# A change to a kernel

A Trainium2 kernel in Tile for eight cores. Each change is traced through the code before it is run; then its result is given, and at the end why.

## The inputs

From the reference program:

~~~python
kernel_name = 'mk_macaron_d1_jaxref_r8_68ff08'
_drawn_inputs = setup_float32
def setup_float32(seed: int=0):
    np.random.seed(seed)
    _w = jnp.asarray
    def _L0_attn_setup():
        import jax, jax.numpy as jnp
        import numpy as np
        D_MODEL = 128
        N_HEADS = 16
        D_K = D_MODEL // N_HEADS
        THETA = 10000.0
        def _rope(x, pos):
            half = D_K // 2
            inv_freq = THETA ** (-jnp.arange(0, half, dtype=jnp.float32) * 2.0 / D_K)
            ang = pos[:, None].astype(jnp.float32) * inv_freq[None, :]
            cos, sin = (jnp.cos(ang), jnp.sin(ang))
            x1, x2 = (x[..., 0::2], x[..., 1::2])
            r1 = x1 * cos - x2 * sin
            r2 = x1 * sin + x2 * cos
            out = jnp.stack([r1, r2], axis=-1).reshape(x.shape)
            return out
        key = jax.random.key(0)
        ks = jax.random.split(key, 5)
        b, s = (4, 256)
        sc = 1.0 / np.sqrt(D_MODEL)
        return {'x': jax.random.normal(ks[0], (b, s, D_MODEL), dtype=jnp.float32), 'Wq': jax.random.normal(ks[1], (D_MODEL, D_MODEL), dtype=jnp.float32) * sc, 'Wk': jax.random.normal(ks[2], (D_MODEL, D_MODEL), dtype=jnp.float32) * sc, 'Wv': jax.random.normal(ks[3], (D_MODEL, D_MODEL), dtype=jnp.float32) * sc, 'Wo': jax.random.normal(ks[4], (D_MODEL, D_MODEL), dtype=jnp.float32) * sc}
    _L0_attn_in = _L0_attn_setup()
    def _L0_ffn_setup():
        import jax, jax.numpy as jnp
        import numpy as np
        B, S, D, F, E = (4, 256, 128, 512, 8)
        LN_EPS = 1e-05
        key = jax.random.key(0)
        ks = jax.random.split(key, 6)
        sc = 0.02
        return {'x': jax.random.normal(ks[0], (B, S, D), dtype=jnp.float32), 'Wr': jax.random.normal(ks[1], (D, E), dtype=jnp.float32) * sc, 'br': jnp.zeros((E,), jnp.float32), 'ln_g': jnp.ones((D,), jnp.float32), 'ln_b': jnp.zeros((D,), jnp.float32), 'W1': jax.random.normal(ks[2], (E, D, F), dtype=jnp.float32) * sc, 'b1': jnp.zeros((E, F), jnp.float32), 'W2': jax.random.normal(ks[3], (E, F, D), dtype=jnp.float32) * sc, 'b2': jnp.zeros((E, D), jnp.float32)}
    _L0_ffn_in = _L0_ffn_setup()
    _d = {'L0_attn_x': _L0_attn_in['x'], 'L0_attn_Wq': _L0_attn_in['Wq'], 'L0_attn_Wk': _L0_attn_in['Wk'], 'L0_attn_Wv': _L0_attn_in['Wv'], 'L0_attn_Wo': _L0_attn_in['Wo'], 'L0_ffn_Wr': _L0_ffn_in['Wr'], 'L0_ffn_br': _L0_ffn_in['br'], 'L0_ffn_ln_g': _L0_ffn_in['ln_g'], 'L0_ffn_ln_b': _L0_ffn_in['ln_b'], 'L0_ffn_W1': _L0_ffn_in['W1'], 'L0_ffn_b1': _L0_ffn_in['b1'], 'L0_ffn_W2': _L0_ffn_in['W2'], 'L0_ffn_b2': _L0_ffn_in['b2']}
    _x0 = _d['L0_attn_x']
    _d['L0_attn_x'] = jax.random.normal(jax.random.fold_in(jax.random.key(0), 1), (4, 1024, 128), dtype=_x0.dtype)
    del _x0
    return _d
def setup_float32(seed=0):
    import zlib
    import numpy as np
    out = dict(_drawn_inputs(seed))
    spreads = {'L0_ffn_br': (0.0, 0.381),
     'L0_ffn_ln_g': (1.0, 0.6),
     'L0_ffn_ln_b': (0.0, 0.8),
     'L0_ffn_b1': (0.0, 0.8),
     'L0_ffn_b2': (0.0, 0.452)}
    factors = {'L0_ffn_Wr': 2.753, 'L0_ffn_W1': 4.869, 'L0_ffn_W2': 3.81}
    for name, (base, spread) in spreads.items():
        noise = np.random.default_rng([zlib.crc32(name.encode()), seed]).standard_normal(out[name].shape)
        drawn = base * np.exp(spread * noise) if base else spread * noise
        out[name] = jnp.asarray(drawn.astype(out[name].dtype))
    for name, factor in factors.items():
        out[name] = (out[name] * factor).astype(out[name].dtype)
    return out
def setup_inputs():
    return {k: jnp.asarray(v).astype(jnp.bfloat16) for k, v in setup_float32(0).items()}
~~~

## The kernel

This version passes the check below. Parts that the changes do not touch are left out, as marked.

~~~python
import numpy as np
import ml_dtypes
import concourse.bass as bass
import concourse.tile as tile
from concourse import mybir
from concourse.replica_groups import get_cc_xor_peer_info
BF = mybir.dt.bfloat16
F32 = mybir.dt.float32
I32 = mybir.dt.int32
A = mybir.AluOpType
F = mybir.ActivationFunctionType
X = mybir.AxisListType.X
ET = mybir.EngineType
POOL = ET.Pool
EPS = 1e-5
E = 8
NEG = -1.0e30
SCALE = 1.0 / float(np.sqrt(8.0))
SAFE = 60.0
def input_shard_spec():
    return {"L0_attn_x": (("core_a", "core_b"), None, None)}
def _tables():
    ident = np.eye(128, dtype=np.float32)
    p = np.arange(128)
    desc = np.tile(8.0 - np.arange(8, dtype=np.float32)[None, :], (128, 1))
    hblk = (p[:, None] // 8 == np.arange(16)[None, :]).astype(np.float32)
    cf = np.concatenate([ident, ident - 1.0 / 128.0, desc, hblk], axis=1)
    m8 = (((p // 8) % 8)[:, None] == np.arange(8)[None, :]).astype(np.float32)
    m8 = np.repeat(m8[:, :, None], 64, axis=2).reshape(128, 512)
    cb = np.concatenate([ident, m8], axis=1).astype(ml_dtypes.bfloat16)
    sel = np.zeros((8, 8, 128), np.float32)
    for e in range(8):
        sel[e, e, :] = 1.0
    sel = sel.reshape(8, 1024).astype(ml_dtypes.bfloat16)
    inv = 10000.0 ** (-np.arange(4, dtype=np.float64) * 2.0 / 8.0)
    core = np.zeros((2, 128, 1088), np.float32)
    freq = inv[(p % 8) // 2]
    kk = np.arange(64)
    for c in range(2):
        pos = (np.arange(8)[:, None] * 128 + c * 64 + np.arange(64)[None, :]).reshape(-1)
        ang = freq[:, None] * pos[None, :]
        core[c, :, 0:512] = np.cos(ang)
        core[c, :, 512:1024] = np.sin(ang)
        core[c, 0:64, 1024:1088] = np.where(kk[:, None] <= kk[None, :], 0.0, NEG)
        core[c, 64:128, 1024:1088] = 0.0 if c else NEG
    return cf, cb, sel, core.astype(ml_dtypes.bfloat16)
def _peer(arm, r_to):
    me = arm.logical
    tgt = me - me % 8 + r_to
    return get_cc_xor_peer_info(me, me ^ tgt, node_id_4=arm.node_id_4)
INF = float("inf")
def _merge(streams, fill, t0=0.0):
    t = t0
    live = []
    for g in streams:
        live.append([g, next(g)])
    while live:
        best, bready = None, INF
        for ent in live:
            r = ent[1][0]
            r = r() if callable(r) else r
            if r <= t:
                best = ent
                break
            if r < bready:
                bready, best = r, ent
        else:
            assert bready < INF, "all streams blocked"
            fill(bready - t)
# ... lines 70 to 75 left out
        except StopIteration:
            live.remove(best)
    return t
def kernel(tc, ins, outs):
    nc = tc.nc
# ... lines 81 to 83 left out
    cf_d = nc.inline_tensor(cf_np, name="cf_tab")
    cb_d = nc.inline_tensor(cb_np, name="cb_tab")
    sel_d = nc.inline_tensor(sel_np, name="sel_tab")
    core_d = nc.inline_tensor(core_np, name="core_tab")
    PS = bass.MemoryType.PSUM
    with (
        tc.tile_pool(name="const", bufs=1) as cp,
        tc.tile_pool(name="work", bufs=2) as wp,
        tc.tile_pool(name="pp", bufs=12) as ppool,
        tc.tile_pool(name="psS", bufs=2, space=PS) as psS,
        tc.tile_pool(name="psO", bufs=1, space=PS) as psO,
        tc.tile_pool(name="psM", bufs=3, space=PS) as psM,
    ):
        pid = nc.sync.partition_id()
        cpar = nc.sync.snap(pid % 2)
        xv = x_in[0, :, :].rearrange("(t h c j) d -> c h j t d", t=4, h=2, c=2)
        xall = cp.tile([128, 4, 128], BF, name="xall")
        warm = cp.tile([128, 1], F32, name="warm")
        nc.vector.memset(warm[:], 0.0)
        for h in range(2):
            nc.sync.dma_start(out=xall[64 * h : 64 * h + 64, :, :], in_=xv[bass.ds(cpar, 1), h].rearrange("o j t d -> (o j) t d"))
        cb = cp.tile([128, 640], BF, name="cb")
        nc.scalar.dma_start(out=cb[:, 0:128], in_=cb_d[:, 0:128])
        wr_b = cp.tile([128, 8], BF, name="wr_b")
        nc.scalar.dma_start(out=wr_b[:], in_=ins["L0_ffn_Wr"][:, :])
        cf = cp.tile([128, 280], F32, name="cf")
        nc.scalar.dma_start(out=cf[:], in_=cf_d[:, :])
        warm2 = cp.tile([128, 1], F32, name="warm2")
        nc.scalar.activation(warm2[:], warm[:], F.Exp)
        sel = cp.tile([128, 1024], BF, name="sel")
        nc.gpsimd.memset(sel[:], 0.0)
        gb_b = cp.tile([128, 2], BF, name="gb_b")
        nc.gpsimd.dma_start(out=gb_b[:, 0:1], in_=ins["L0_ffn_ln_g"][:].rearrange("(p o) -> p o", o=1))
        nc.gpsimd.dma_start(out=gb_b[:, 1:2], in_=ins["L0_ffn_ln_b"][:].rearrange("(p o) -> p o", o=1))
        br_b = cp.tile([128, 8], BF, name="br_b")
        nc.gpsimd.dma_start(out=br_b[:], in_=ins["L0_ffn_br"][:].partition_broadcast(128))
        nc.gpsimd.dma_start(out=sel[0:8, :], in_=sel_d[:, :])
        b1r = cp.tile([128, 512], BF, name="b1r")
        nc.gpsimd.memset(b1r[:], 0.0)
        b2r = cp.tile([8, 128], BF, name="b2r")
        dum = cp.tile([128, 512], BF, name="dum")
        nc.vector.memset(dum[:], 0.0)
        nc.gpsimd.dma_start(out=b1r[0:8, :], in_=ins["L0_ffn_b1"][:, :])
        nc.gpsimd.dma_start(out=b2r[:], in_=ins["L0_ffn_b2"][:, :])
        w1 = []
        for q in range(4):
            a = cp.tile([128, 2, 512], BF, name=f"w1_{q}")
            nc.sync.dma_start(out=a[:], in_=ins["L0_ffn_W1"][2 * q : 2 * q + 2, :, :].rearrange("e d f -> d e f"))
            w1.append(a)
        w2t = [cp.tile([128, 4, 4, 128], BF, name=f"w2_{q}") for q in range(2)]
        wqkvo = cp.tile([128, 4, 128], BF, name="wqkvo")
        for i, nm in enumerate(("Wq", "Wk", "Wv", "Wo")):
            nc.sync.dma_start(out=wqkvo[:, i, :], in_=ins["L0_attn_" + nm][:, :])
        for q in range(2):
            nc.sync.dma_start(
                out=w2t[q][:], in_=ins["L0_ffn_W2"][4 * q : 4 * q + 4, :, :].rearrange("e (p c) d -> p e c d", c=4)
            )
        ct = cp.tile([128, 1088], BF, name="ct")
        nc.sync.dma_start(out=ct[:], in_=core_d[bass.ds(cpar, 1), :, :].rearrange("o p f -> (o p) f"))
        nc.sync.dma_start(out=cb[:, 128:640], in_=cb_d[:, 128:640])
        identf = cf[:, 0:128]
        cmat = cf[:, 128:256]
        desc8 = cf[:, 256:264]
        hblk = cf[:, 264:280]
        identb = cb[:, 0:128]
        m8 = cb[:, 128:640].rearrange("p (j q) -> p j q", j=8)
        cmask = ct[:, 1024:1088]
        nhalf = cp.tile([128, 8], F32, name="nhalf")
        nc.vector.memset(nhalf[:], -0.5)
        one4 = cp.tile([128, 1], F32, name="one4")
        nc.vector.memset(one4[:], 1.0)
        powd = cp.tile([128, 1], F32, name="powd")
        nc.gpsimd.tensor_tensor(out=powd[:], in0=one4[:], in1=nhalf[:, 0:1], op=A.pow)
        ln2 = cp.tile([128, 1], F32, name="ln2")
        nc.vector.memset(ln2[:], float(np.log(2.0)))
        QK = [cp.tile([128, 3, 128], BF, name=f"QK{t}") for t in range(4)]
        V = [cp.tile([128, 2, 16, 9], BF, name=f"V{t}") for t in range(4)]
        G = [cp.tile([128, 8, 128], BF, name=f"G{t}") for t in range(4)]
        x1 = [cp.tile([128, 128], F32, name=f"x1_{t}") for t in range(4)]
        x2 = [cp.tile([128, 128], F32, name=f"x2_{t}") for t in range(4)]
# ... lines 164 to 166 left out
        wr = cp.tile([128, 8], F32, name="wr")
        nc.scalar.copy(wr[:], wr_b[:])
        gb = cp.tile([128, 2], F32, name="gb")
        nc.scalar.copy(gb[:], gb_b[:])
        br = cp.tile([128, 8], F32, name="br")
        nc.scalar.copy(br[:], br_b[:])
        def dummy(n):
            dp = psO.tile([128, 512], F32, name="dp", tag="o")
            for _ in range(n):
                nc.tensor.matmul(dp[:], lhsT=dum[:, 0:128], rhs=dum[:], start=True, stop=True)
        def bankM():
            return psM.tile([128, 512], F32, name="bm", tag="m")
        def router(lps, sc, nt):
            small = lambda nm: wp.tile([128, nt, 8], F32, name=nm, tag=f"{nm}{nt}")
            bc = lambda ap: ap.unsqueeze(2).to_broadcast([128, nt, 8])
            L2 = small("L2")
            val = small("val")
            ex = small("ex")
            ex2 = small("ex2")
            m2 = wp.tile([128, nt], F32, name="m2", tag=f"m2{nt}")
            mx = wp.tile([128, nt], F32, name="mx", tag=f"mx{nt}")
            ssum = wp.tile([128, nt], F32, name="ssum", tag=f"ssum{nt}")
            rs = wp.tile([128, nt], F32, name="rs", tag=f"rs{nt}")
            oh = wp.tile([128, nt, 8], BF, name="oh", tag=f"oh{nt}")
            ghb = wp.tile([128, nt, 8], BF, name="ghb", tag=f"ghb{nt}")
            ohg = small("ohg")
            if nt == 1:
                nc.vector.scalar_tensor_tensor(out=L2[:, 0, :], in0=lps[:, 0, :], scalar=sc, in1=br[:], op0=A.mult, op1=A.add)
                nc.vector.reduce_max(out=mx[:], in_=L2[:], axis=X)
                nc.vector.scalar_tensor_tensor(out=val[:, 0, :], in0=L2[:, 0, :], scalar=mx[:], in1=desc8, op0=A.is_equal, op1=A.mult)
                nc.vector.reduce_max(out=m2[:], in_=val[:], axis=X)
                nc.vector.tensor_scalar(out=oh[:, 0, :], in0=val[:, 0, :], scalar1=m2[:], scalar2=None, op0=A.is_equal)
            else:
                L = small("L")
                nc.vector.tensor_tensor(out=L[:], in0=lps, in1=bc(sc), op=A.mult)
                nc.vector.tensor_tensor(out=L2[:], in0=L[:], in1=br[:].unsqueeze(1).to_broadcast([128, nt, 8]), op=A.add)
                nc.vector.reduce_max(out=mx[:], in_=L2[:], axis=X)
# ... lines 204 to 208 left out
            def gate():
                nc.gpsimd.tensor_tensor(out=ex[:], in0=L2[:], in1=bc(mx[:]), op=A.subtract)
                nc.scalar.activation(ex2[:], ex[:], F.Exp, bias=ln2[:])
                nc.vector.reduce_sum(out=ssum[:], in_=ex2[:], axis=X)
                nc.vector.reciprocal(out=rs[:], in_=ssum[:])
                nc.vector.tensor_tensor(out=ohg[:], in0=oh[:], in1=bc(rs[:]), op=A.mult)
                nc.gpsimd.tensor_tensor(out=ghb[:], in0=oh[:], in1=bc(rs[:]), op=A.mult)
                return ohg
            def gate_t(gT):
                gp = psM.tile([8, 512], BF, name="gtp", tag="m")
                for i in range(nt):
                    nc.tensor.transpose(gp[:, i * 128 : i * 128 + 128], ghb[:, i, :], identb)
                nc.vector.tensor_copy(out=gT, in_=gp[:, 0 : nt * 128])
            return oh, gate, gate_t
        ev = {}
        def at_ev(*names):
            return lambda: max(ev.get(n, INF) for n in names)
        def layers(nt, ohT, gT, xm_of, ohg_of, finish, hpool, act, pre=None, gate_t=None):
            N = nt * 128
            per = 512 // N
            if hpool is psS:
                hb = psS.tile([128, 4, N], F32, name="hps", tag="S")
                hv = [hb[:, c, :] for c in range(4)]
            else:
                bks = [bankM() for _ in range(4 // per)]
                hv = [bks[c // per][:, (c % per) * N : (c % per) * N + N] for c in range(4)]
            u = N * 0.0005
            yield (0.0, 4 * u)
            for c in range(4):
                nc.tensor.matmul(hv[c], lhsT=b1r[:, c::4], rhs=ohT, start=(c % per == 0), stop=False, skip_group_check=True)
            for e in range(8):
                if pre is not None:
                    yield from pre(e)
                if e == 6 and gate_t is not None:
                    yield (0.0, 0.1 * nt)
                    gate_t()
                t = yield (0.0, 4 * u)
                for c in range(4):
                    nc.tensor.matmul(hv[c], lhsT=w1[e // 2][:, e % 2, c::4], rhs=xm_of(e), start=False, stop=(e == 7), skip_group_check=True)
            hs = wp.tile([128, 4, N], BF, name="hs", tag=f"hs{nt}")
            for k in range(4 // per):
                src = hv[k * per].rearrange("p n -> p n") if per == 1 else None
                if hpool is psS:
                    src = hb[:, k * per : k * per + per, :]
                else:
                    src = bks[k][:].rearrange("p (c n) -> p c n", c=per)
                if act and k % 2 == 0:
                    nc.scalar.activation(hs[:, k * per : k * per + per, :], src, F.Relu)
                else:
                    nc.vector.tensor_scalar(out=hs[:, k * per : k * per + per, :], in0=src, scalar1=0.0, scalar2=None, op0=A.max)
            rdy = t + 4 * u + (1.0 if act or nt == 1 else 1.6)
            for i in range(nt):
                sl = slice(i * 128, i * 128 + 128)
                ysel = wp.tile([128, 8, 128], BF, name="ysel")
                for hf in range(2):
                    yp = None
                    for c in range(4):
                        t = yield (rdy, 0.26)
                        if c == 0:
                            yp = bankM()
                        nc.tensor.matmul(yp[:], lhsT=hs[:, c, sl], rhs=w2t[hf][:, :, c, :], start=(c == 0), stop=(c == 3))
                    nc.vector.tensor_tensor(
                        out=ysel[:, 4 * hf : 4 * hf + 4, :], in0=yp[:].rearrange("p (e d) -> p e d", e=4),
                        in1=ohg_of(i)[:, 4 * hf : 4 * hf + 4].unsqueeze(2).to_broadcast([128, 4, 128]), op=A.mult,
                    )
                t = yield (t + 1.2, 0.6)
                yb = bankM()[:, 0:128]
                nc.tensor.matmul(yb, lhsT=gT[:, sl], rhs=b2r[:], start=True, stop=False)
                for e in range(8):
                    nc.tensor.matmul(yb, lhsT=identb, rhs=ysel[:, e, :], start=False, stop=(e == 7))
                finish(i, yb, t + 0.6)
        xm1 = cp.tile([128, 8, 512], BF, name="xm1")
        ohT1 = cp.tile([128, 512], BF, name="ohT1")
        nc.vector.memset(ohT1[:], 0.0)
        ohT2 = cp.tile([128, 2, 256], BF, name="ohT2")
        nc.gpsimd.memset(ohT2[:], 0.0)
        gT1 = cp.tile([8, 512], BF, name="gT1")
        def front():
# ... lines 287 to 289 left out
            wrc = cp.tile([128, 2, 8], BF, name="wrc")
            nc.scalar.copy(wrc[:, 0, :], wps[:, 0:8])
            xtp = psS.tile([128, 4, 128], BF, name="xtp", tag="S")
            for i in range(4):
                nc.tensor.transpose(xtp[:, i, :], xall[:, i, :], identb)
            xT = cp.tile([128, 512], BF, name="xT")
            nc.scalar.copy(xT[:], xtp[:].rearrange("p a b -> p (a b)"))
            mv = wp.tile([128, 4, 2], F32, name="mv4")
            ab = wp.tile([128, 2, 4], F32, name="ab4")
            rr = wp.tile([128, 2, 4], F32, name="rr4")
            sts = wp.tile([128, 4, 6], F32, name="st4")
# ... lines 301 to 316 left out
            nb = wp.tile([128, 4], F32, name="nb4")
            nc.gpsimd.tensor_tensor(out=nb[:], in0=mv[:, :, 0], in1=rr[:, 1, :], op=A.mult)
            nbn = wp.tile([128, 4], F32, name="nbn4")
            nc.gpsimd.tensor_scalar(out=nbn[:], in0=nb[:], scalar1=-1.0, scalar2=None, op0=A.mult)
            zc = cp.tile([128, 4, 128], BF, name="zc")
# ... lines 322 to 327 left out
            otp = psM.tile([8, 4, 128], BF, name="otp", tag="m")
# ... lines 329 to 331 left out
            xnT = cp.tile([128, 512], BF, name="xnT4")
            ztp = psS.tile([128, 4, 128], BF, name="ztp", tag="S")
# ... lines 334 to 338 left out
            mk = cp.tile([128, 4, 512], BF, name="mk4")
            def masks(e):
                if e == 0:
                    for k in range(3):
                        yield from mask1(k)
                elif e + 2 < 8:
                    yield from mask1(e + 2)
            def mask1(e):
                yield (0.0, 0.3)
                mp = bankM()
                nc.tensor.matmul(mp[:], lhsT=sel[:, e * 128 : e * 128 + 128], rhs=ohT1[:], start=True, stop=True)
                if e % 2 == 0:
                    nc.vector.tensor_tensor(out=xm1[:, e, :], in0=mp[:], in1=xnT[:], op=A.mult)
                else:
                    nc.scalar.copy(mk[:, e // 2, :], mp[:])
                    nc.vector.tensor_tensor(out=xm1[:, e, :], in0=mk[:, e // 2, :], in1=xnT[:], op=A.mult)
            return gate, masks, lambda: gate_t(gT1[:])
        wT = cp.tile([128, 5, 128], BF, name="wT")
        woT = [cp.tile([64, 2, 128], BF, name=f"woT{h}") for h in range(2)]
        def prep_w():
            t = yield (1.0, 0.4)
            pw = psM.tile([128, 4, 128], BF, name="pw", tag="m")
            for i in range(3):
                nc.tensor.transpose(pw[:, i, :], wqkvo[:, i, :], identb)
            for i, dst in ((0, 0), (1, 1), (2, 4)):
                nc.scalar.copy(wT[:, dst, :], pw[:, i, :])
            for i in range(2):
                sv = pw[:, i, :].rearrange("p (i two) -> p i two", two=2)
                dv = wT[:, 2 + i, :].rearrange("p (i two) -> p i two", two=2)
                nc.scalar.mul(dv[:, :, 0], sv[:, :, 1], -1.0)
                nc.scalar.copy(dv[:, :, 1], sv[:, :, 0])
            wop = cp.tile([128, 2, 64], BF, name="wop")
            wov = wqkvo[:, 3, :].rearrange("p (j two d) -> p two j d", two=2, d=8)
            for par in range(2):
                nc.scalar.copy(wop[:, par, :].rearrange("p (j d) -> p j d", d=8), wov[:, par])
            t = yield (t + 1.8, 0.2)
            pw2 = psM.tile([64, 2, 128], BF, name="pw2", tag="m")
            for par in range(2):
                nc.tensor.transpose(pw2[:, par, :], wop[:, par, :], identb)
            nc.scalar.copy(woT[0][:], pw2[:])
            nc.scalar.copy(woT[1][:], pw2[:])
            ev["w"] = t + 1.0
        def qkv(t):
            now = yield (at_ev(("x1", t), "w"), 0.0)
            st = wp.tile([128, 6], F32, name="st")
            nc.vector.bn_stats(out=st[:], in_=x1[t][:])
            mv = wp.tile([128, 2], F32, name="mvq")
            nc.vector.bn_aggr(out=mv[:], in_=st[:])
            ab = wp.tile([128, 1], F32, name="ab2")
            nc.vector.tensor_scalar(out=ab[:], in0=mv[:, 1:2], scalar1=EPS, scalar2=None, op0=A.add)
            rr = wp.tile([128, 1], F32, name="rr2")
            nc.gpsimd.tensor_tensor(out=rr[:], in0=ab[:], in1=nhalf[:, 0:1], op=A.pow)
            xa = wp.tile([128, 128], BF, name="xa")
            nc.vector.tensor_scalar(out=xa[:], in0=x1[t][:], scalar1=mv[:, 0:1], scalar2=rr[:, 0:1], op0=A.subtract, op1=A.mult)
            now = yield (now + 1.5, 0.1)
            xps = psM.tile([128, 128], BF, name="xps", tag="m")
            nc.tensor.transpose(xps[:], xa[:], identb)
            xaT = wp.tile([128, 128], BF, name="xaT")
            nc.scalar.copy(xaT[:], xps[:])
            now = yield (now + 0.6, 0.45)
            qk = psM.tile([128, 4, 128], F32, name="qk", tag="m")
            for i in range(4):
                nc.tensor.matmul(qk[:, i, :], lhsT=wT[:, i, :], rhs=xaT[:], start=True, stop=True)
            vp = psM.tile([64, 2, 128], F32, name="vp", tag="m")
            for hb in range(2):
                nc.tensor.matmul(vp[:, hb, :], lhsT=xaT[:, 64 * hb : 64 * hb + 64], rhs=wT[:, 4, :], start=True, stop=True)
            t1 = wp.tile([128, 2, 128], F32, name="t1")
            t2 = wp.tile([128, 2, 128], F32, name="t2")
            cos = ct[:, t * 128 : t * 128 + 128].unsqueeze(1).to_broadcast([128, 2, 128])
            sin = ct[:, 512 + t * 128 : 640 + t * 128].unsqueeze(1).to_broadcast([128, 2, 128])
            nc.vector.tensor_tensor(out=t1[:], in0=qk[:, 0:2, :], in1=cos, op=A.mult)
            nc.vector.tensor_tensor(out=t2[:], in0=qk[:, 2:4, :], in1=sin, op=A.mult)
            nc.vector.tensor_tensor(out=QK[t][:, 0:2, :], in0=t1[:], in1=t2[:], op=A.add)
            nc.scalar.copy(V[t][0:64, :, :, 0:8], vp[:].rearrange("p s (h d) -> p s h d", d=8))
            for arm in tc.SwitchCoreId([POOL], n=128):
                pi = _peer(arm, (arm.logical % 8) ^ 1)
                kw = dict(remote_sem=cc.sems[t], pid=pi.peer_pid, routing_id=pi.peer_routing_id, dma_engine_mask=pi.peer_dma_mask)
                cc.remote_dma(QK[t][:, 2, :], QK[t][:, 1, :], **kw)
                cc.remote_dma(V[t][64:128], V[t][0:64], **kw)
            ev["own", t] = now + 0.45 + 1.5
            ev["kv", t] = now + 0.45 + 1.6 + 2.5
        mxs = cp.tile([16, 4, 3], F32, name="mxs")
        hblkb = cp.tile([128, 16], BF, name="hblkb")
        nc.scalar.copy(hblkb[:], hblk)
        def norms(t, a, b, now):
            sq = wp.tile([128, b - a, 128], BF, name="sq", tag=f"sq{b - a}")
            nc.vector.tensor_tensor(out=sq[:], in0=QK[t][:, a:b, :], in1=QK[t][:, a:b, :], op=A.mult)
            now = yield (now + 0.4, 0.07 * (b - a))
            nps = bankM()[0:16, 0 : 128 * (b - a)].rearrange("p (a b) -> p a b", a=b - a)
            nc.tensor.matmul(nps, lhsT=hblkb[:], rhs=sq[:], start=True, stop=True)
            nc.vector.tensor_reduce(out=mxs[:, t, a:b], in_=nps, axis=X, op=A.max)
            return now
        def guard(half):
            for t in (2 * half, 2 * half + 1):
                now = yield (at_ev(("own", t)), 0.0)
                now = yield from norms(t, 0, 2, now)
            for t in (2 * half, 2 * half + 1):
                now = yield (at_ev(("kv", t)), 0.0)
                cc.wait_inc(cc.sems[t], 32, acquire=[QK[t][:, 2, :], V[t][64:128]])
                now = yield from norms(t, 2, 3, now)
            km = wp.tile([16, 2, 1], F32, name="km")
            nc.vector.tensor_reduce(out=km[:, 0, :], in_=mxs[:, 0 : 2 * half + 2, 1:3], axis=mybir.AxisListType.XY, op=A.max)
            nc.vector.tensor_reduce(out=km[:, 1, :], in_=mxs[:, 2 * half : 2 * half + 2, 0], axis=X, op=A.max)
            pr = wp.tile([16, 1], F32, name="pr")
            nc.vector.tensor_tensor(out=pr[:], in0=km[:, 0, :], in1=km[:, 1, :], op=A.mult)
            now = yield (now + 1.0, 0.05)
            bp = bankM()
            nc.tensor.matmul(bp[0:1, 0:16], lhsT=pr[:], rhs=cf[0:16, 0:16], start=True, stop=True)
            bm_ = wp.tile([1, 1], F32, name="bmx")
            nc.vector.reduce_max(out=bm_[:], in_=bp[0:1, 0:16], axis=X)
            fl = wp.tile([1, 1], I32, name="fl")
            nc.vector.tensor_scalar(out=fl[:], in0=bm_[:], scalar1=(SAFE / SCALE) ** 2, scalar2=None, op0=A.is_gt)
            yield (now + 0.6, 0.8)
            v = nc.values_load(fl[0:1, 0:1], min_val=0, max_val=1)
            with tc.If(v > 0):
                true_max(half)
        def build_bq(s, eng):
            t, hb = s // 2, s % 2
            bq = wp.tile([128, 8, 64], BF, name="bq", bufs=4)
            eng.tensor_tensor(
                out=bq[:], in0=QK[t][:, 0, 64 * hb : 64 * hb + 64].unsqueeze(1).to_broadcast([128, 8, 64]), in1=m8, op=A.mult
            )
            return bq
        def op_view(ob, hb):
            return ob[:, 144 * hb : 144 * hb + 144].rearrange("p (j v) -> p j v", v=18)
        def normalise(ob):
            at = wp.tile([128, 2, 8, 8], BF, name="at")
            rz = wp.tile([128, 2, 8], F32, name="rz")
            ov = ob[:, 0:288].rearrange("p (s j v) -> p s j v", s=2, v=18)
            for par in range(2):
                ps_ = slice(64 * par, 64 * par + 64)
                nc.vector.reciprocal(out=rz[ps_, :, :], in_=ov[ps_, :, :, 9 * par + 8])
                nc.vector.tensor_tensor(
                    out=at[ps_, :, :, :], in0=ov[ps_, :, :, 9 * par : 9 * par + 8], in1=rz[ps_, :, :].unsqueeze(3).to_broadcast([64, 2, 8, 8]), op=A.mult
                )
            return at
        def proj_t(ob, at):
            aps = ob[0:64, 288:416].bitcast(BF).rearrange("p (s q) -> p s q", s=2)
            for hb in range(2):
                nc.tensor.transpose(aps[:, hb, :], at[:, hb].rearrange("p j d -> p (j d)"), identb)
            aT = wp.tile([64, 2, 128], BF, name="aT")
            nc.vector.tensor_copy(out=aT[:], in_=aps)
            return aT
        def proj_o(ob, aT, w):
            wps = ob[:, 0:128]
            for hb in range(2):
                hs_ = slice(64 * hb, 64 * hb + 64)
                for par in range(2):
                    nc.tensor.matmul(wps[hs_, :], lhsT=aT[:, hb, 64 * par : 64 * par + 64], rhs=w[:, par, :], start=(par == 0), stop=(par == 1), skip_group_check=True)
            return wps
        def true_max(half):
            cm2 = wp.tile([128, 128], BF, name="cm2")
            nc.vector.tensor_copy(out=cm2[:].rearrange("p (a q) -> p a q", a=2), in_=cmask.unsqueeze(1).to_broadcast([128, 2, 64]))
            slots = range(4 * half, 4 * half + 4)
            bqz = cp.tile([128, 4, 16, 64], BF, name=f"bqz{half}")
            osb = cp.tile([128, 4, 8, 18], F32, name=f"osb{half}")
            nc.vector.memset(bqz[:], 0.0)
            for k, s in enumerate(slots):
                qs = QK[s // 2][:, 0, 64 * (s % 2) : 64 * (s % 2) + 64]
                for g in range(2):
                    gs = slice(64 * g, 64 * g + 64)
                    nc.vector.tensor_tensor(
                        out=bqz[gs, k, 8 * g : 8 * g + 8, :], in0=qs[gs].unsqueeze(1).to_broadcast([64, 8, 64]), in1=m8[gs], op=A.mult
                    )
            with tc.For_i(0, 8) as j:
                for k, s in enumerate(slots):
                    n = (s + 1) * 128
                    sp = psS.tile([128, 1024], F32, name="slp", tag="S")
                    lq = bqz[:, k, bass.ds(j * 2, 2), :].rearrange("p a q -> p (a q)")
                    for kt in range(s + 1):
                        if kt == s:
                            nc.tensor.matmul(sp[:, s * 128 : n], lhsT=cm2[:], rhs=identb, start=True, stop=False, skip_group_check=True)
                        for o in range(2):
                            nc.tensor.matmul(
                                sp[:, kt * 128 + o * 64 : kt * 128 + o * 64 + 64], lhsT=lq,
                                rhs=QK[kt // 2][:, 1 + o, 64 * (kt % 2) : 64 * (kt % 2) + 64],
                                start=(kt != s), stop=True, skip_group_check=True,
                            )
                    mx = wp.tile([128, 1], F32, name="smx")
                    nc.vector.reduce_max(out=mx[:], in_=sp[:, 0:n], axis=X)
                    nm = wp.tile([128, 1], F32, name="snm")
                    nc.vector.tensor_scalar(out=nm[:], in0=mx[:], scalar1=-SCALE, scalar2=None, op0=A.mult)
                    pe = wp.tile([128, 1024], BF, name="spe", bufs=1)
                    nc.scalar.activation(pe[:, 0:n], sp[:, 0:n], F.Exp, scale=SCALE, bias=nm[:])
                    acc = (psS if half else psO).tile([128, 512], F32, name="acc", tag="S" if half else "o")
                    for kt in range(s + 1):
                        tp = psM.tile([128, 128], BF, name="stp", tag="m")
                        nc.tensor.transpose(tp[:], pe[:, kt * 128 : kt * 128 + 128], identb)
                        pT = wp.tile([128, 128], BF, name="spT")
                        nc.vector.tensor_copy(out=pT[:], in_=tp[:])
                        nc.tensor.matmul(
                            acc[:, 0:18], lhsT=pT[:], rhs=V[kt // 2][:, kt % 2, bass.ds(j * 2, 2), :],
                            start=(kt == 0), stop=(kt == s), skip_group_check=True,
                        )
                    nc.vector.tensor_copy(out=osb[:, k, bass.ds(j, 1), :], in_=acc[:, 0:18].unsqueeze(1))
            for i, t in enumerate((2 * half, 2 * half + 1)):
                ob = (psS if half else psO).tile([128, 512], F32, name="obt", tag="S" if half else "o")
                at = normalise(osb[:, 2 * i : 2 * i + 2].rearrange("p s j v -> p (s j v)"))
                wps = proj_o(ob, proj_t(ob, at), woT[half])
                nc.vector.tensor_tensor(out=x1[t][:], in0=wps, in1=x1[t][:], op=A.add)
            for t in (2 * half, 2 * half + 1):
                nc.vector.memset(QK[t][:, 0, :], 0.0)
            nc.vector.memset(woT[half][:], 0.0)
        ob_of = {}
        def attention(half):
            units = [(s, kt) for s in range(4 * half, 4 * half + 4) for kt in range(s + 1)]
            bqs = {}
            pts = {}
            eend = {}
            ns = npv = 0
            act = 0.0
            now = yield (at_ev(("guard", half)), 0.0)
            bqt = {}
            for k, s in enumerate(range(4 * half, 4 * half + 4)):
                e0 = nc.vector if k == 0 else nc.gpsimd
                bqs[s] = build_bq(s, e0)
                bqt[s] = now + (0.6 if k == 0 else 1.4 * k)
            n = len(units)
            def rs():
                if ns >= n or ns >= npv + 10:
                    return INF
                r = bqt[units[ns][0]]
                return max(r, eend[ns - 2] + 0.05) if ns >= 2 else r
            def rp():
                if npv >= ns:
                    return INF
                s, kt = units[npv]
                r = eend[npv] + 0.1
                if kt == 0 and s % 2 == 0 and s > 0:
                    r = max(r, ev.get(("ob", s // 2 - 1), INF))
                return r
            while npv < n:
                nxt_s = rs() <= rp()
                now = yield ((lambda: min(rs(), rp())), 0.3 if nxt_s else 0.24)
                if rs() <= now:
                    s, kt = units[ns]
                    tk, hk = kt // 2, kt % 2
                    sp = psS.tile([128, 2, 512], F32, name="sp", tag="S")
                    for g in range(2):
                        if kt == s:
                            nc.tensor.matmul(
                                sp[:, g, :], lhsT=identb, rhs=cmask.unsqueeze(1).to_broadcast([128, 8, 64]), start=True, stop=False, skip_group_check=True
                            )
                    for g in range(2):
                        for o in range(2):
                            nc.tensor.matmul(
                                sp[64 * o : 64 * o + 64, g, :],
                                lhsT=QK[tk][64 * g : 64 * g + 64, 1 + o, 64 * hk : 64 * hk + 64],
                                rhs=bqs[s][64 * g : 64 * g + 64, :, :],
                                start=(kt != s), stop=True, skip_group_check=True,
                            )
                    pt = ppool.tile([128, 16, 64], BF, name="pt")
# ... lines 591 to 595 left out
                else:
                    s, kt = units[npv]
                    tk, hk, t = kt // 2, kt % 2, s // 2
                    if kt == 0 and s % 2 == 0:
                        ob_of[t] = psO.tile([128, 512], F32, name="ob", tag="o")
# ... lines 601 to 610 left out
        def fin_att(t):
            now = yield (at_ev(("pv", t)), 0.0)
            ob = ob_of[t]
            at = normalise(ob)
            now = yield (now + 1.0, 0.15)
            aT = proj_t(ob, at)
            now = yield (now + 0.55, 0.2)
            wps = proj_o(ob, aT, woT[t // 2])
            nc.vector.tensor_tensor(out=x2[t][:], in0=wps, in1=x1[t][:], op=A.add)
            ev["ob", t] = now + 0.6
            ev["x2", t] = now + 0.6
        def moe2(tiles):
            nt = len(tiles)
            N = 128 * nt
            now = yield (at_ev(*[("x2", t) for t in tiles]), 0.0)
            mv = wp.tile([128, nt, 2], F32, name="mv", tag=f"mv{nt}")
            for i, tt in enumerate(tiles):
                st = wp.tile([128, 6], F32, name="st")
                nc.vector.bn_stats(out=st[:], in_=x2[tt][:])
                nc.vector.bn_aggr(out=mv[:, i, :], in_=st[:])
            ab = wp.tile([128, 2, nt], F32, name="ab", tag=f"ab{nt}")
            nc.vector.tensor_scalar(out=ab[:, 0, :], in0=mv[:, :, 1], scalar1=1.0 + EPS, scalar2=EPS * EPS, op0=A.mult, op1=A.add)
            nc.vector.tensor_scalar(out=ab[:, 1, :], in0=mv[:, :, 1], scalar1=EPS, scalar2=None, op0=A.add)
            rr = wp.tile([128, 2, nt], F32, name="rr", tag=f"rr{nt}")
            nc.gpsimd.tensor_tensor(out=rr[:], in0=ab[:], in1=nhalf[:, 0 : 2 * nt].rearrange("p (a b) -> p a b", a=2), op=A.pow)
            z = wp.tile([128, nt, 128], F32, name="z", tag=f"z{nt}")
# ... lines 637 to 640 left out
            sA = wp.tile([128, nt], F32, name="sA", tag=f"sA{nt}")
            nc.gpsimd.tensor_tensor(out=sA[:], in0=rr[:, 1, :], in1=ab[:, 0, :], op=A.mult)
            sB = wp.tile([128, nt], F32, name="sB", tag=f"sB{nt}")
# ... lines 644 to 648 left out
            zT = wp.tile([128, N], F32, name="zT", tag=f"zT{nt}")
            nc.vector.tensor_copy(out=zT[:], in_=zps[:, 0:N])
            xnT = wp.tile([128, N], BF, name="xnT", tag=f"xnT{nt}")
# ... lines 652 to 658 left out
            otp = psM.tile([8, 512], BF, name="otp", tag="m")
# ... lines 660 to 663 left out
            gT = wp.tile([8, N], BF, name="gT", tag=f"gT{nt}")
            ohg = gate()
            xm = wp.tile([128, 8, N], BF, name="xm", tag=f"xm{nt}", bufs=1 if nt > 1 else 2)
# ... lines 667 to 684 left out
            def finish(i, yb, te):
                t = tiles[i]
                nc.vector.tensor_tensor(out=G[t][:, 0, :], in0=yb, in1=x2[t][:], op=A.add)
                gather(t)
            yield from layers(nt, ohT, gT[:], lambda e: xm[:, e, :], lambda i: ohg[:, i, :], finish, psM, False, masks, lambda: gate_t(gT[:]))
        def gather(t):
            for arm in tc.SwitchCoreId([POOL], n=128):
                me = arm.logical % 8
                if me == 0:
                    tot = 0
                    for r in range(1, 8):
                        a = get_cc_xor_peer_info(arm.logical + r, r, node_id_4=arm.node_id_4)
                        tot += bin(a.peer_dma_mask).count("1")
                    cc.wait_inc(cc.sems[4 + t], tot, acquire=[G[t][:, 1:8, :]])
                else:
                    pi = _peer(arm, 0)
                    cc.remote_dma(
                        G[t][:, me, :], G[t][:, 0, :], remote_sem=cc.sems[4 + t],
                        pid=pi.peer_pid, routing_id=pi.peer_routing_id, dma_engine_mask=pi.peer_dma_mask,
                    )
            ov = out[:, :, :].rearrange("b (t h c j) d -> t h c j b d", t=4, h=2, c=2)
            for h in range(2):
                for c in range(2):
                    nc.sync.dma_start(out=ov[t, h, c], in_=G[t][64 * h : 64 * h + 64, c::2, :])
        shared = [QK[t][:, 2, :] for t in range(4)] + [V[t][64:128] for t in range(4)] + [G[t][:, 1:8, :] for t in range(4)]
        with tc.collective(replica_groups=[list(range(8))], shared_outs=shared, sems=8) as cc:
            def fin1(half):
                def f(i, yb, te):
                    t = 2 * half + i
                    nc.vector.tensor_tensor(out=x1[t][:], in0=yb, in1=xall[:, t, :], op=A.add)
                    ev["x1", t] = te + 0.4
                return f
            with tc.manual_schedule(engines={ET.PE, ET.DVE, ET.Activation}):
                gate1, masks1, gt1 = front()
            with tc.manual_schedule(engines={ET.PE, ET.Activation}):
                ohg1 = gate1()
                A_, B_ = slice(0, 256), slice(256, 512)
                def m1b():
                    yield (0.0, 0.0)
                    yield from layers(2, ohT1[:, B_], gT1[:, B_], lambda e: xm1[:, e, B_], lambda i: ohg1[:, 2 + i, :], fin1(1), psS, True)
                def guards():
                    yield from guard(0)
                    ev["guard", 0] = 0.0
                    yield from guard(1)
                    ev["guard", 1] = 0.0
                def moe2s():
                    yield from moe2([0, 1])
                    yield from moe2([2])
                    yield from moe2([3])
                def fill(gap):
                    if ("kv", 0) not in ev and gap > 0.5:
                        dummy(int(gap / 0.3))
                _merge([
                    attention(0), attention(1), fin_att(0), fin_att(1), fin_att(2), fin_att(3), guards(),
                    qkv(0), qkv(1), qkv(2), qkv(3),
                    layers(2, ohT1[:, A_], gT1[:, A_], lambda e: xm1[:, e, A_], lambda i: ohg1[:, i, :], fin1(0), psS, True, masks1, gt1),
                    prep_w(), m1b(), moe2s(),
                ], fill)
~~~

## The check

Each version is built for the chip and then run in the instruction-level simulator with its race detector on. The run must end, and the outputs must be finite and agree with the reference within bounds. A version can fail by a data race, a semaphore race, a deadlock, NaN or inf, wrong values, a read of memory that it has not written, or a refusal by the build. The simulator fills memory that was never written with NaN and refuses most reads of bytes that still belong to an earlier tile. Tile gives a tile its slot at its first write; tiles of one tag take their slots in the order in which the code first writes them, while other ready work may be reordered; a deadlock over slots is found when the kernel is built.

## Change 1, to the kernel above

~~~diff
--- before.py
+++ after.py
@@ -27,7 +27,7 @@
     cf = np.concatenate([ident, ident - 1.0 / 128.0, desc, hblk], axis=1)
     m8 = (((p // 8) % 8)[:, None] == np.arange(8)[None, :]).astype(np.float32)
     m8 = np.repeat(m8[:, :, None], 64, axis=2).reshape(128, 512)
-    cb = np.concatenate([ident, m8], axis=1).astype(ml_dtypes.bfloat16)
+    cb = np.concatenate([ident, m8, hblk @ hblk.T], axis=1).astype(ml_dtypes.bfloat16)
     sel = np.zeros((8, 8, 128), np.float32)
     for e in range(8):
         sel[e, e, :] = 1.0
@@ -102,7 +102,7 @@
         nc.vector.memset(warm[:], 0.0)
         for h in range(2):
             nc.sync.dma_start(out=xall[64 * h : 64 * h + 64, :, :], in_=xv[bass.ds(cpar, 1), h].rearrange("o j t d -> (o j) t d"))
-        cb = cp.tile([128, 640], BF, name="cb")
+        cb = cp.tile([128, 768], BF, name="cb")
         nc.scalar.dma_start(out=cb[:, 0:128], in_=cb_d[:, 0:128])
         wr_b = cp.tile([128, 8], BF, name="wr_b")
         nc.scalar.dma_start(out=wr_b[:], in_=ins["L0_ffn_Wr"][:, :])
@@ -140,7 +140,7 @@
             )
         ct = cp.tile([128, 1088], BF, name="ct")
         nc.sync.dma_start(out=ct[:], in_=core_d[bass.ds(cpar, 1), :, :].rearrange("o p f -> (o p) f"))
-        nc.sync.dma_start(out=cb[:, 128:640], in_=cb_d[:, 128:640])
+        nc.sync.dma_start(out=cb[:, 128:768], in_=cb_d[:, 128:768])
         identf = cf[:, 0:128]
         cmat = cf[:, 128:256]
         desc8 = cf[:, 256:264]
@@ -148,8 +148,11 @@
         identb = cb[:, 0:128]
         m8 = cb[:, 128:640].rearrange("p (j q) -> p j q", j=8)
         cmask = ct[:, 1024:1088]
+        bmask = cb[:, 640:768]
         nhalf = cp.tile([128, 8], F32, name="nhalf")
         nc.vector.memset(nhalf[:], -0.5)
+        quart = cp.tile([128, 1], F32, name="quart")
+        nc.vector.memset(quart[:], 0.25)
         one4 = cp.tile([128, 1], F32, name="one4")
         nc.vector.memset(one4[:], 1.0)
         powd = cp.tile([128, 1], F32, name="powd")
@@ -415,40 +418,56 @@
                 kw = dict(remote_sem=cc.sems[t], pid=pi.peer_pid, routing_id=pi.peer_routing_id, dma_engine_mask=pi.peer_dma_mask)
                 cc.remote_dma(QK[t][:, 2, :], QK[t][:, 1, :], **kw)
                 cc.remote_dma(V[t][64:128], V[t][0:64], **kw)
-            ev["own", t] = now + 0.45 + 1.5
-            ev["kv", t] = now + 0.45 + 1.6 + 2.5
-        mxs = cp.tile([16, 4, 3], F32, name="mxs")
+            ev["own", t] = now + 0.45 + 1.0
+            ev["kv", t] = now + 0.45 + 1.2 + 2.5
         hblkb = cp.tile([128, 16], BF, name="hblkb")
         nc.scalar.copy(hblkb[:], hblk)
-        def norms(t, a, b, now):
-            sq = wp.tile([128, b - a, 128], BF, name="sq", tag=f"sq{b - a}")
-            nc.vector.tensor_tensor(out=sq[:], in0=QK[t][:, a:b, :], in1=QK[t][:, a:b, :], op=A.mult)
-            now = yield (now + 0.4, 0.07 * (b - a))
-            nps = bankM()[0:16, 0 : 128 * (b - a)].rearrange("p (a b) -> p a b", a=b - a)
-            nc.tensor.matmul(nps, lhsT=hblkb[:], rhs=sq[:], start=True, stop=True)
-            nc.vector.tensor_reduce(out=mxs[:, t, a:b], in_=nps, axis=X, op=A.max)
-            return now
+        kq = cp.tile([16, 1], F32, name="kq")
+        def key_bound():
+            now = yield (at_ev("w"), 0.1)
+            gp = bankM()[:, 0:128]
+            nc.tensor.matmul(gp, lhsT=wT[:, 1, :], rhs=wT[:, 1, :], start=True, stop=True)
+            gs = cp.tile([128, 128], BF, name="gs")
+            nc.vector.scalar_tensor_tensor(out=gs[:], in0=gp, scalar=1.0e4, in1=bmask, op0=A.min, op1=A.mult)
+            now = yield (now + 0.9, 0.1)
+            g2 = bankM()[:, 0:128]
+            nc.tensor.matmul(g2, lhsT=gs[:], rhs=gs[:], start=True, stop=True)
+            g2s = cp.tile([128, 128], F32, name="g2s")
+            nc.vector.tensor_copy(out=g2s[:], in_=g2)
+            g4 = cp.tile([128, 128], F32, name="g4")
+            nc.gpsimd.tensor_tensor(out=g4[:], in0=g2s[:], in1=g2s[:], op=A.mult)
+            rsum = cp.tile([128, 1], F32, name="rsum")
+            nc.vector.reduce_sum(out=rsum[:], in_=g4[:], axis=X)
+            now = yield (now + 2.5, 0.1)
+            hp = bankM()
+            nc.tensor.matmul(hp[0:16, 0:1], lhsT=hblk, rhs=rsum[:], start=True, stop=True)
+            tr4 = cp.tile([16, 1], F32, name="tr4")
+            nc.vector.tensor_copy(out=tr4[:], in_=hp[0:16, 0:1])
+            nc.gpsimd.tensor_tensor(out=kq[:], in0=tr4[:], in1=quart[0:16, :], op=A.pow)
+        mxs = cp.tile([16, 4], F32, name="mxs")
         def guard(half):
             for t in (2 * half, 2 * half + 1):
                 now = yield (at_ev(("own", t)), 0.0)
-                now = yield from norms(t, 0, 2, now)
-            for t in (2 * half, 2 * half + 1):
-                now = yield (at_ev(("kv", t)), 0.0)
-                cc.wait_inc(cc.sems[t], 32, acquire=[QK[t][:, 2, :], V[t][64:128]])
-                now = yield from norms(t, 2, 3, now)
-            km = wp.tile([16, 2, 1], F32, name="km")
-            nc.vector.tensor_reduce(out=km[:, 0, :], in_=mxs[:, 0 : 2 * half + 2, 1:3], axis=mybir.AxisListType.XY, op=A.max)
-            nc.vector.tensor_reduce(out=km[:, 1, :], in_=mxs[:, 2 * half : 2 * half + 2, 0], axis=X, op=A.max)
+                sq = wp.tile([128, 128], BF, name="sq")
+                nc.vector.tensor_tensor(out=sq[:], in0=QK[t][:, 0, :], in1=QK[t][:, 0, :], op=A.mult)
+                now = yield (now + 0.4, 0.07)
+                nps = bankM()[0:16, 0:128]
+                nc.tensor.matmul(nps, lhsT=hblkb[:], rhs=sq[:], start=True, stop=True)
+                nc.vector.reduce_max(out=mxs[:, t : t + 1], in_=nps, axis=X)
             pr = wp.tile([16, 1], F32, name="pr")
-            nc.vector.tensor_tensor(out=pr[:], in0=km[:, 0, :], in1=km[:, 1, :], op=A.mult)
-            now = yield (now + 1.0, 0.05)
+            nc.vector.scalar_tensor_tensor(
+                out=pr[:], in0=mxs[:, 2 * half + 1 : 2 * half + 2], scalar=mxs[:, 2 * half : 2 * half + 1], in1=kq[:], op0=A.max, op1=A.mult
+            )
+            now = yield (now + 0.8, 0.05)
             bp = bankM()
             nc.tensor.matmul(bp[0:1, 0:16], lhsT=pr[:], rhs=cf[0:16, 0:16], start=True, stop=True)
             bm_ = wp.tile([1, 1], F32, name="bmx")
             nc.vector.reduce_max(out=bm_[:], in_=bp[0:1, 0:16], axis=X)
             fl = wp.tile([1, 1], I32, name="fl")
-            nc.vector.tensor_scalar(out=fl[:], in0=bm_[:], scalar1=(SAFE / SCALE) ** 2, scalar2=None, op0=A.is_gt)
-            yield (now + 0.6, 0.8)
+            nc.vector.tensor_scalar(out=fl[:], in0=bm_[:], scalar1=(SAFE / SCALE) ** 2 / 128.0, scalar2=None, op0=A.is_gt)
+            for t in (2 * half, 2 * half + 1):
+                cc.wait_inc(cc.sems[t], 32, acquire=[QK[t][:, 2, :], V[t][64:128]])
+            yield (max(now + 0.6, ev["kv", 2 * half + 1]), 0.8)
             v = nc.values_load(fl[0:1, 0:1], min_val=0, max_val=1)
             with tc.If(v > 0):
                 true_max(half)
@@ -461,9 +480,9 @@
             return bq
         def op_view(ob, hb):
             return ob[:, 144 * hb : 144 * hb + 144].rearrange("p (j v) -> p j v", v=18)
-        def normalise(ob):
-            at = wp.tile([128, 2, 8, 8], BF, name="at")
-            rz = wp.tile([128, 2, 8], F32, name="rz")
+        def normalise(ob, sfx=""):
+            at = wp.tile([128, 2, 8, 8], BF, name="at", tag="at" + sfx)
+            rz = wp.tile([128, 2, 8], F32, name="rz", tag="rz" + sfx)
             ov = ob[:, 0:288].rearrange("p (s j v) -> p s j v", s=2, v=18)
             for par in range(2):
                 ps_ = slice(64 * par, 64 * par + 64)
@@ -472,11 +491,11 @@
                     out=at[ps_, :, :, :], in0=ov[ps_, :, :, 9 * par : 9 * par + 8], in1=rz[ps_, :, :].unsqueeze(3).to_broadcast([64, 2, 8, 8]), op=A.mult
                 )
             return at
-        def proj_t(ob, at):
+        def proj_t(ob, at, sfx=""):
             aps = ob[0:64, 288:416].bitcast(BF).rearrange("p (s q) -> p s q", s=2)
             for hb in range(2):
                 nc.tensor.transpose(aps[:, hb, :], at[:, hb].rearrange("p j d -> p (j d)"), identb)
-            aT = wp.tile([64, 2, 128], BF, name="aT")
+            aT = wp.tile([64, 2, 128], BF, name="aT", tag="aT" + sfx)
             nc.vector.tensor_copy(out=aT[:], in_=aps)
             return aT
         def proj_o(ob, aT, w):
@@ -520,21 +539,21 @@
                     nc.vector.tensor_scalar(out=nm[:], in0=mx[:], scalar1=-SCALE, scalar2=None, op0=A.mult)
                     pe = wp.tile([128, 1024], BF, name="spe", bufs=1)
                     nc.scalar.activation(pe[:, 0:n], sp[:, 0:n], F.Exp, scale=SCALE, bias=nm[:])
-                    acc = (psS if half else psO).tile([128, 512], F32, name="acc", tag="S" if half else "o")
+                    acc = sp[:, 512:530]
                     for kt in range(s + 1):
-                        tp = psM.tile([128, 128], BF, name="stp", tag="m")
-                        nc.tensor.transpose(tp[:], pe[:, kt * 128 : kt * 128 + 128], identb)
+                        tp = sp[:, 64 * kt : 64 * kt + 64].bitcast(BF)
+                        nc.tensor.transpose(tp, pe[:, kt * 128 : kt * 128 + 128], identb)
                         pT = wp.tile([128, 128], BF, name="spT")
-                        nc.vector.tensor_copy(out=pT[:], in_=tp[:])
+                        nc.vector.tensor_copy(out=pT[:], in_=tp)
                         nc.tensor.matmul(
-                            acc[:, 0:18], lhsT=pT[:], rhs=V[kt // 2][:, kt % 2, bass.ds(j * 2, 2), :],
+                            acc, lhsT=pT[:], rhs=V[kt // 2][:, kt % 2, bass.ds(j * 2, 2), :],
                             start=(kt == 0), stop=(kt == s), skip_group_check=True,
                         )
-                    nc.vector.tensor_copy(out=osb[:, k, bass.ds(j, 1), :], in_=acc[:, 0:18].unsqueeze(1))
+                    nc.vector.tensor_copy(out=osb[:, k, bass.ds(j, 1), :], in_=acc.unsqueeze(1))
             for i, t in enumerate((2 * half, 2 * half + 1)):
-                ob = (psS if half else psO).tile([128, 512], F32, name="obt", tag="S" if half else "o")
-                at = normalise(osb[:, 2 * i : 2 * i + 2].rearrange("p s j v -> p (s j v)"))
-                wps = proj_o(ob, proj_t(ob, at), woT[half])
+                ob = psS.tile([128, 512], F32, name="obt", tag="S")
+                at = normalise(osb[:, 2 * i : 2 * i + 2].rearrange("p s j v -> p (s j v)"), "s")
+                wps = proj_o(ob, proj_t(ob, at, "s"), woT[half])
                 nc.vector.tensor_tensor(out=x1[t][:], in0=wps, in1=x1[t][:], op=A.add)
             for t in (2 * half, 2 * half + 1):
                 nc.vector.memset(QK[t][:, 0, :], 0.0)
@@ -738,5 +757,5 @@
                     attention(0), attention(1), fin_att(0), fin_att(1), fin_att(2), fin_att(3), guards(),
                     qkv(0), qkv(1), qkv(2), qkv(3),
                     layers(2, ohT1[:, A_], gT1[:, A_], lambda e: xm1[:, e, A_], lambda i: ohg1[:, i, :], fin1(0), psS, True, masks1, gt1),
-                    prep_w(), m1b(), moe2s(),
+                    prep_w(), key_bound(), m1b(), moe2s(),
                 ], fill)
~~~

### Trace

1. The hunks in order.
 - `cb` table gains `hblk @ hblk.T`, so 640 becomes 768 columns. The `cb` tile and its second DMA follow.
 - `bmask = cb[:, 640:768]` and `quart` [128,1] are new.
 - `ev["own"]` and `ev["kv"]` estimates change; `norms` goes.
 - `key_bound()` is new: three tag "m" banks, tiles `gs`, `g2s`, `g4`, `rsum`, `tr4`, `kq`.
 - `mxs` becomes [16,4]; `guard` measures only queries, and `cc.wait_inc` moves behind `fl`.
 - `normalise` and `proj_t` take a suffix, giving tags "ats", "rzs", "aTs".
 - In `true_max`, `acc` and `tp` become views of `sp`, and `obt` always comes from `psS`.
 - `key_bound()` joins the merge list after `prep_w()`.

2. Table and tile. `hblk` is [128,16], so the product is [128,128] and the row is 128+512+128 = 768. `cb[:, 0:128]` and `cb[:, 128:768]` together write all columns before `bmask` is read by dependency. `m8` still reads 128:640. SBUF growth is about 256 B for `cb`, 1.3 KiB for the cp tiles and 1.7 KiB for the suffixed tags, with the two old `sq` tags removed; the growth is small.

3. Operands of `key_bound`. `gp` is [128,128] from `wT[:, 1, :]` against itself, written by `prep_w` before `ev["w"]`. The `scalar_tensor_tensor` has one PSUM input, `gp`, and one SBUF input, `bmask`. The second matmul is bf16 into fp32. `g4` multiplies on GpSimd from `g2s` in SBUF, so no PSUM operand reaches that engine. `hp` uses fp32 `hblk` and fp32 `rsum`; `tr4` copies it to SBUF before the GpSimd `pow` with `quart[0:16, :]`. All sums have fp32 outputs. These are legal.

4. Is the bound valid? `wT[:, 1, :]` maps d to output, so the Gram matrix is W Wᵀ over outputs; `bmask` keeps 8x8 head blocks. `gs.T gs` is the square of each block, the squared entries summed per block give tr(G⁴), and the power 0.25 is at least the largest eigenvalue. `xa` is normalised without a gain, so its squared norm is at most about 128, and the rotation keeps norms. The threshold is divided by 128 to match. With the weights as drawn (scaled by `sc`) the query norm squared is about 8 on average and perhaps 50 at most; `kq` is about 2. The product near 100 lies under 28800/128 = 225, so the branch is most likely not taken. If taken, it is the exact-maximum path. The values close.

5. Can `pr` read `kq` before `key_bound` writes it in trace order? `guards()` stands before `key_bound()` in the list, so a ready guard wins. Lines 70 to 75 of `_merge` are left out; the send of the start time is taken from `now = yield`. Let T be the end of the first `layers` matmuls. `prep_w` runs at T, then its second part near T+3.5, giving "w" at about T+4.5. The second tile's matmuls of that `layers` outrank `key_bound`, so its first step comes near T+7.5. Its second step is ready at +0.9 and runs after the `layers` finish, near T+9.2; the third is ready 2.5 later, near T+11.7.
 The guard needs `own` of t=0 and t=1. x1[0] is at about T+5.7, own 0 near T+9.6. x1[1] is near T+9.6, then `qkv(1)` adds 1.5, 0.6 and 1.45, giving own 1 past T+13. `pr` follows own 1 by at least 0.4. The writer of `kq` is traced more than a microsecond earlier, and only `m1b` competes below it. The read finds `kq` written, though the margin rests on estimates rather than on an event.

6. `mxs` columns. Half 0 writes columns 0 and 1, and reads `mxs[:, 1:2]` and `mxs[:, 0:1]`; half 1 writes and reads 2 and 3. All operands of `pr` are [16,1] at partition 0. No unwritten column is read.

7. Moved `cc.wait_inc`. For half 0 it is traced after `("own", 0)` and `("own", 1)`, which are set behind both `cc.remote_dma` calls of each t. Two sends of 16 make the 32 for `sems[0]`, likewise `sems[1]`; each is waited on once. Every core traces sends of t=0,1 before those waits, so neither peer waits before its own sends in that order. `ev["kv", 2*half+1]` is set together with `own`, so the lookup in the new `yield` finds its key.
 The removed `norms(t, 2, 3)` was the first reader of `QK[t][:, 2, :]`. The next readers are `true_max` and `attention`; `acquire=[QK[t][:, 2, :], V[t][64:128]]` makes the wait their writer, and `attention` waits for `("guard", half)`, set afterwards. The order remains.

8. Could PE stall for ever at `hp`? `hp` waits for `rsum`, hence GpSimd `g4`. A wait on `sems[0]` needs the peer's `qkv(0)`, whose PE work stands before the third `key_bound` step. The wait on `sems[1]` stands behind `remote_dma` of t=1 and behind `g4` in the code. Nothing in `g4` depends on an arrival. No cycle appears.

9. `true_max` aliasing. `sp` is [128,1024] fp32, 4 KiB, two banks. `acc = sp[:, 512:530]` starts at byte 2048, bank 1. `tp` for kt=0 is columns 0:64, for kt=3 192:256, for kt=7 448:512, all in bank 0; 64 fp32 words hold 128 bf16. Does a transpose clear the bits under the open `acc` sum? The Trainium skill's PSUM page states that a first-matmul flag clears one bank only, and that a 2-byte transpose never accumulates and clears its bank likewise; bank 0 is not `acc`'s bank. Scores in both banks are read by `reduce_max` and the `Exp` into `pe` before the overwrite, by dependency on one tile. Transposes are even length and unit step. For s=3, n = 512 and bank 1 is untouched until `acc` starts with kt==0. Copies of `tp` and later transposes share a bank of one tile, which Tile orders. This closes.

10. Slots. "S" has two slots of two banks, "o" one, "m" three: eight banks as before. In the branch each `sp` frees after `osb` is copied, so even one free slot suffices; a held `hps` cannot block it. `obt` in `psS` removes the second simultaneous "o" demand. `key_bound` banks are each read by DVE in the same step and freed without later PE work.

11. Suffixed tags: `normalise` and `proj_t` without a suffix keep "at", "rz", "aT" for `fin_att`; the branch uses its own. Every tile is still written in full over both `par` halves before `proj_t`.

12. Weighing: no fault was found. The riskiest new access is the read of `kq` in `pr`, closed by the `yield (at_ev(("own", t)), 0.0)` for the second tile, which lies later than `now = yield (now + 2.5, 0.1)` of `key_bound`. The forecast is that the version passes.

Verdict before the run: it passes the check (chance of passing: 85 in 100).

### Result

The version passed the check.

## Why change 1 passed

A near version deadlocked:

~~~text
concourse.bass_interp.DeadlockException: Deadlock detected!
Tile at_2373 (needed by I-2150, BassTileConditionalBlock from kernel.py::472) is waiting for a slot of tag 'at' (without tag= or offset=, a tile's tag is its name) of pool 'work' (bufs=2); only 1 of that tag's slots is held (by at_2130), but this control-flow block can't start until as many are free as its body uses.
If the tiles on a line above must be live at the same time, raise bufs= for their tag or give some of them another tag.
Core 0, ins I-2408, InstTensorTensor from kernel.py::477 deadlocked waiting for instruction I-2404, InstMemset from kernel.py::559 to complete in instruction I-2408
[cut]
~~~

From that version to this one (the hunks that bear on the fault; one other is left out):

~~~diff
--- before.py
+++ after.py
@@ -481,7 +481,7 @@
         def op_view(ob, hb):
             return ob[:, 144 * hb : 144 * hb + 144].rearrange("p (j v) -> p j v", v=18)
-        def normalise(ob):
-            at = wp.tile([128, 2, 8, 8], BF, name="at")
-            rz = wp.tile([128, 2, 8], F32, name="rz")
+        def normalise(ob, sfx=""):
+            at = wp.tile([128, 2, 8, 8], BF, name="at", tag="at" + sfx)
+            rz = wp.tile([128, 2, 8], F32, name="rz", tag="rz" + sfx)
             ov = ob[:, 0:288].rearrange("p (s j v) -> p s j v", s=2, v=18)
             for par in range(2):
@@ -492,9 +492,9 @@
                 )
             return at
-        def proj_t(ob, at):
+        def proj_t(ob, at, sfx=""):
             aps = ob[0:64, 288:416].bitcast(BF).rearrange("p (s q) -> p s q", s=2)
             for hb in range(2):
                 nc.tensor.transpose(aps[:, hb, :], at[:, hb].rearrange("p j d -> p (j d)"), identb)
-            aT = wp.tile([64, 2, 128], BF, name="aT")
+            aT = wp.tile([64, 2, 128], BF, name="aT", tag="aT" + sfx)
             nc.vector.tensor_copy(out=aT[:], in_=aps)
             return aT
@@ -547,12 +547,12 @@
                         nc.vector.tensor_copy(out=pT[:], in_=tp)
                         nc.tensor.matmul(
-                            acc[:, 0:18], lhsT=pT[:], rhs=V[kt // 2][:, kt % 2, bass.ds(j * 2, 2), :],
+                            acc, lhsT=pT[:], rhs=V[kt // 2][:, kt % 2, bass.ds(j * 2, 2), :],
                             start=(kt == 0), stop=(kt == s), skip_group_check=True,
                         )
-                    nc.vector.tensor_copy(out=osb[:, k, bass.ds(j, 1), :], in_=acc[:, 0:18].unsqueeze(1))
+                    nc.vector.tensor_copy(out=osb[:, k, bass.ds(j, 1), :], in_=acc.unsqueeze(1))
             for i, t in enumerate((2 * half, 2 * half + 1)):
-                ob = (psS if half else psO).tile([128, 512], F32, name="obt", tag="S" if half else "o")
-                at = normalise(osb[:, 2 * i : 2 * i + 2].rearrange("p s j v -> p (s j v)"))
-                wps = proj_o(ob, proj_t(ob, at), woT[half])
+                ob = psS.tile([128, 512], F32, name="obt", tag="S")
+                at = normalise(osb[:, 2 * i : 2 * i + 2].rearrange("p s j v -> p (s j v)"), "s")
+                wps = proj_o(ob, proj_t(ob, at, "s"), woT[half])
                 nc.vector.tensor_tensor(out=x1[t][:], in0=wps, in1=x1[t][:], op=A.add)
             for t in (2 * half, 2 * half + 1):
~~~

The weak place is `with tc.If(v > 0): true_max(half)` traced while `fin_att` is half done. In `fin_att`, `at` is written by `normalise(ob)` and released only by the transposes in `proj_t`, one `yield` later. PE is under `tc.manual_schedule`, so if the half-1 guard's block is traced in that gap, those transposes stand behind the block.

The near version gave both users tag 'at'. The message states the deciding rule: only one of two slots was held, by `at_2130`, yet the block "can't start until as many are free as its body uses". The block waited for the slot and the slot's release waited behind the block. That `at_2130` belongs to `fin_att(0)` or `fin_att(1)` is likely; the message does not name it.

`tag="at" + sfx`, called with "s" in the branch, removes that demand. `tag="aT" + sfx` does the same for `aT`, which `fin_att` also holds across a `yield`; the change to `obt` bears only on half 0, since the half-1 branch already took it from `psS`, and no `ob` is written before the half-0 guard. The first kernel shares 'at' as well. Only the place where `_merge` put its guard kept it safe, and the change moves that place through the new guard times (likely, since lines 70 to 75 are left out).

On a chip. No chip run of this version is shown, and a pass in the simulator leaves that open.

The trace in hindsight. Step 11 came nearest: it saw that the branch has its own tags, but not that the block needs them free before it starts.

Step 10 is false: "even one free slot suffices; a held `hps` cannot block it". By the message a block waits for as many slots as its body uses. The body's repeated `sp` tiles use tag "S" with bufs=2, likely both, so a `hps` with matmuls still to be traced could block it. The step's "second simultaneous "o" demand" is false too: only the half-0 branch took "o", one tile after another, and `attention(0)` writes the first `ob` after that branch.

The pass settles that this did not happen here and that `kq` was written before `pr` read it. Step 5's times rested on the left-out `_merge` lines, and step 4's "perhaps 50 at most" was a guess.

To carry over. When a Tile `If` body shares a tag with code that keeps a tile of it live across a point where the block may be placed, count the slots the whole body uses against those free there. One free slot is not enough for a body that uses two, if the holder's release is queued behind the block on a manually ordered engine.
